# A change to a kernel

A Trainium2 kernel in Tile for eight cores. Each change is traced through the code before it is run; then its result is given, and at the end why.

## The inputs

From the reference program:

~~~python
kernel_name = 'mk_seq_preln_d1_jaxref_r4_edf942'
_drawn_inputs = setup_float32
def setup_float32(seed: int=0):
    np.random.seed(seed)
    _w = jnp.asarray
    def _L0_attn_setup():
        import jax, jax.numpy as jnp
        import numpy as np
        import math
        B, S, D = (8, 512, 256)
        def _trunc_normal(key, shape, fan_in, fan_out):
            std = math.sqrt(2.0 / (fan_in + fan_out))
            return jax.random.truncated_normal(key, -3.0, 3.0, shape, jnp.float32) * std
        key = jax.random.key(0)
        kx, kq, kk, kv, ko = jax.random.split(key, 5)
        return {'in_features': jax.random.normal(kx, (B, S, D), jnp.float32), 'Wq': _trunc_normal(kq, (D, D), D, D), 'Wk': _trunc_normal(kk, (D, D), D, D), 'Wv': _trunc_normal(kv, (D, D), D, D), 'Wo': _trunc_normal(ko, (D, D), D, D)}
    _L0_attn_in = _L0_attn_setup()
    def _L0_ffn_setup():
        import jax, jax.numpy as jnp
        import numpy as np
        E = 8
        D = 256
        H = 512
        TOP_K = 2
        key = jax.random.key(0)
        k_x, k_g, k_w1, k_w2 = jax.random.split(key, 4)
        B, S = (4, 512)
        inp = {'input': jax.random.normal(k_x, (B, S, D), dtype=jnp.float32), 'Wg': jax.random.normal(k_g, (D, E), dtype=jnp.float32) * 0.02, 'W1': jax.random.normal(k_w1, (E, D, H), dtype=jnp.float32) * 0.02, 'b1': jnp.zeros((E, H), dtype=jnp.float32), 'W2': jax.random.normal(k_w2, (E, H, D), dtype=jnp.float32) * 0.02, 'b2': jnp.zeros((E, D), dtype=jnp.float32)}
        return inp
    _L0_ffn_in = _L0_ffn_setup()
    _d = {'L0_attn_in_features': _L0_attn_in['in_features'], 'L0_attn_Wq': _L0_attn_in['Wq'], 'L0_attn_Wk': _L0_attn_in['Wk'], 'L0_attn_Wv': _L0_attn_in['Wv'], 'L0_attn_Wo': _L0_attn_in['Wo'], 'L0_ffn_Wg': _L0_ffn_in['Wg'], 'L0_ffn_W1': _L0_ffn_in['W1'], 'L0_ffn_b1': _L0_ffn_in['b1'], 'L0_ffn_W2': _L0_ffn_in['W2'], 'L0_ffn_b2': _L0_ffn_in['b2']}
    _x0 = _d['L0_attn_in_features']
    _d['L0_attn_in_features'] = jax.random.normal(jax.random.fold_in(jax.random.key(0), 1), (1, 4096, 256), dtype=_x0.dtype)
    del _x0
    return _d
def setup_float32(seed=0):
    import zlib
    import numpy as np
    out = dict(_drawn_inputs(seed))
    spreads = {'L0_ffn_b1': (0.0, 0.365), 'L0_ffn_b2': (0.0, 0.1)}
    factors = {}
    for name, (base, spread) in spreads.items():
        noise = np.random.default_rng([zlib.crc32(name.encode()), seed]).standard_normal(out[name].shape)
        drawn = base * np.exp(spread * noise) if base else spread * noise
        out[name] = jnp.asarray(drawn.astype(out[name].dtype))
    for name, factor in factors.items():
        out[name] = (out[name] * factor).astype(out[name].dtype)
    return out
def setup_inputs():
    return {k: jnp.asarray(v).astype(jnp.bfloat16) for k, v in setup_float32(0).items()}
~~~

## The kernel

This version passes the check below.

~~~python
import contextlib
import ml_dtypes
import numpy as np
import concourse.bass as bass
import concourse.tile as tile
from concourse import bass_isa, mybir
BF = mybir.dt.bfloat16
F32 = mybir.dt.float32
I32 = mybir.dt.int32
U32 = mybir.dt.uint32
ACT = mybir.ActivationFunctionType
ALU = mybir.AluOpType
AX = mybir.AxisListType
EPS = 1e-5
SCALE = 1.0 / 16.0
CAP = 56
BOUND = 70.0
def input_shard_spec():
    return {}
def kernel(tc, ins, outs):
    nc = tc.nc
    x = ins["L0_attn_in_features"][0]
    out = outs[0][0]
    pid = nc.sync.partition_id()
    p = np.arange(128)[:, None]
    mask_np = np.stack([(8 * (p % 16) + p // 16 <= 8 * np.arange(16)[None, :] + c) for c in range(8)])
    mask_tab = nc.inline_tensor(mask_np.astype(ml_dtypes.bfloat16), name="mask_tab")
    cb_np = np.concatenate(
        [
            np.eye(128),
            (p < np.arange(128)[None, :]).astype(np.float64),
            np.broadcast_to(np.arange(1, CAP + 1)[None, :], (128, CAP)),
            np.broadcast_to(np.arange(8)[None, :], (128, 8)),
        ],
        axis=1,
    )
    cb_tab = nc.inline_tensor(cb_np.astype(ml_dtypes.bfloat16), name="cb_tab")
    st = contextlib.ExitStack()
    with st:
        const = st.enter_context(tc.sbuf_pool(name="const", bufs=1))
        work = st.enter_context(tc.sbuf_pool(name="work", bufs=3))
        ptp = st.enter_context(tc.sbuf_pool(name="ptp", bufs=4))
        ps_s = st.enter_context(tc.psum_pool(name="ps_s", bufs=3))
        ps_o = st.enter_context(tc.psum_pool(name="ps_o", bufs=1))
        ps_t = st.enter_context(tc.psum_pool(name="ps_t", bufs=3))
        xq = const.tile([128, 4, 256], BF, name="xq")
        xqv = x.rearrange("(j p c) d -> p j c d", p=128, c=8)
        for js in (slice(0, 1), slice(1, 4)):
            nc.sync.dma_start(out=xq[:, js].unsqueeze(2), in_=xqv[:, js, bass.ds(pid, 1), :])
        EN = mybir.EngineType
        order = tc.manual_schedule(engines={EN.PE, EN.Pool})
        order.__enter__()
        start = tc.manual_schedule(engines={EN.PE, EN.Pool, EN.DVE, EN.Activation})
        start.__enter__()
        epst = const.tile([128, 1], F32, name="epst")
        nc.vector.memset(epst[:], EPS)
        dummy = const.tile([128, 1], F32, name="dummy")
        nc.scalar.activation(dummy[:], epst[:], ACT.Sqrt)
        cb = const.tile([128, 128 + 128 + CAP + 8], BF, name="cb")
        nc.scalar.dma_start(out=cb[:], in_=cb_tab[:, :])
        wts = {n: const.tile([128, 2, 256], BF, name=n) for n in ("Wq", "Wk", "Wv", "Wo")}
        def load_w(eng, n):
            eng.dma_start(out=wts[n][:], in_=ins["L0_attn_" + n].rearrange("(t p) d -> p t d", p=128))
        load_w(nc.scalar, "Wq")
        load_w(nc.scalar, "Wk")
        mask = const.tile([128, 16], BF, name="mask")
        nc.sync.dma_start(out=mask[:], in_=mask_tab[bass.ds(pid, 1), :, :].rearrange("o p i -> (o p) i"))
        ident = cb[:, 0:128]
        upper = cb[:, 128:256]
        iota_c = cb[:, 256:256 + CAP]
        iota8 = cb[:, 256 + CAP:264 + CAP]
        wg = const.tile([128, 2, 8], BF, name="wg")
        nc.sync.dma_start(out=wg[:], in_=ins["L0_ffn_Wg"].rearrange("(t p) e -> p t e", p=128))
        b1r = const.tile([32, 128], BF, name="b1r")
        nc.sync.dma_start(out=b1r[:], in_=ins["L0_ffn_b1"].rearrange("e (t p) -> (e t) p", p=128))
        load_w(nc.sync, "Wv")
        load_w(nc.sync, "Wo")
        w1 = const.tile([128, 8, 2, 512], BF, name="w1")
        w2 = const.tile([128, 8, 4, 256], BF, name="w2")
        w1v = ins["L0_ffn_W1"].rearrange("e (t p) h -> p e t h", p=128)
        w2v = ins["L0_ffn_W2"].rearrange("e (t p) d -> p e t d", p=128)
        xnq = [const.tile([128, 256], BF, name="xnq%d" % j) for j in range(4)]
        xnqT = [const.tile([128, 16, 2, 8], BF, name="xnqT%d" % j) for j in range(4)]
        vn = [const.tile([128, 8, 256], BF, name="vn%d" % j) for j in range(4)]
        xnT = [const.tile([128, 8, 256], BF, name="xnT%d" % j) for j in range(4)]
        qT = [const.tile([128, 2, 256], BF, name="qT%d" % h) for h in range(2)]
        res = [const.tile([128, 256], BF, name="res%d" % j) for j in range(4)]
        late = [const.tile([128, 8, 256], BF, name="late%d" % j) for j in range(4)]
        flags = const.tile([1, 8, 8], F32, name="flags")
        every = [const.tile([128, 8, 256], BF, name="every%d" % j) for j in range(4)]
        cc = st.enter_context(tc.collective(replica_groups=[list(range(8))], shared_outs=[v[:] for v in vn + xnT + every + late + [flags]], sems=17))
        mhalf = const.tile([128, 4], F32, name="mhalf")
        nc.gpsimd.memset(mhalf[:], -0.5)
        def rsqrt(y, v, n):
            ve = work.tile([128, n], F32, name="nv%d" % n)
            nc.vector.tensor_scalar(out=ve[:], in0=v, scalar1=EPS, scalar2=None, op0=ALU.add)
            nc.gpsimd.tensor_tensor(out=y, in0=ve[:], in1=mhalf[:, 0:n], op=ALU.pow)
        def ln(dst, src, js):
            n = len(js)
            stats = work.tile([128, n, 6], F32, name="stats%d" % n)
            mv = work.tile([128, n, 2], F32, name="mv%d" % n)
            rstd = work.tile([128, n], F32, name="rstd%d" % n)
            for i, j in enumerate(js):
                nc.vector.bn_stats(out=stats[:, i, :], in_=src(j))
                nc.vector.bn_aggr(out=mv[:, i, :], in_=stats[:, i, :])
            rsqrt(rstd[:], mv[:, :, 1], n)
            for i, j in enumerate(js):
                nc.vector.tensor_scalar(out=dst(j), in0=src(j), scalar1=mv[:, i, 0:1], scalar2=rstd[:, i:i + 1], op0=ALU.subtract, op1=ALU.mult)
        warm = const.tile([128, 512], BF, name="warm")
        nc.vector.memset(warm[:], 0.0)
        pw = ps_s.tile([128, 512], F32, name="pw", tag="s")
        def warm_up(n):
            for _ in range(n):
                nc.tensor.matmul(pw[:], lhsT=warm[:, 0:128], rhs=warm[:], start=True, stop=True)
        warm_up(6)
        stats = const.tile([128, 4, 6], F32, name="statsq")
        mv = const.tile([128, 4, 2], F32, name="mvq")
        std = const.tile([128, 4], F32, name="stdq")
        rstd = const.tile([128, 4], F32, name="rstdq")
        M = const.tile([128, 2, 256], BF, name="M")
        def stat(j):
            nc.vector.bn_stats(out=stats[:, j, :], in_=xq[:, j, :])
        def aggr(j):
            nc.vector.bn_aggr(out=mv[:, j, :], in_=stats[:, j, :])
        def root(js):
            nc.scalar.activation(std[:, js], mv[:, js, 1], ACT.Sqrt, bias=epst[:])
        def norm(j):
            nc.vector.tensor_scalar(out=xnq[j][:], in0=xq[:, j, :], scalar1=mv[:, j, 0:1], scalar2=rstd[:, j:j + 1], op0=ALU.subtract, op1=ALU.mult)
        def turn(j):
            pt = ps_t.tile([128, 2, 128], BF, name="ptq", tag="t")
            for a in range(2):
                nc.tensor.transpose(pt[:, a, :], xnq[j][:, 128 * a:128 * a + 128], ident)
            nc.vector.tensor_copy(xnqT[j][:].rearrange("p b k a -> p k a b"), pt[:].rearrange("p k (a b) -> p k a b", b=16))
            nc.vector.memset(xnq[j][:, 255:256], 1.0)
        def send_keys(j):
            inc = cc.remote_dma_broadcast_einops(xnT[j][:], xnqT[j][:].rearrange("p b k a -> p (b k a)"), remote_sem=cc.sems[j], repeat="R p f -> S p R f")
            cc.wait_inc(cc.sems[j], inc, acquire=[xnT[j][:]])
            inc = cc.remote_dma_broadcast_einops(
                vn[j][:], xnq[j][:], remote_sem=cc.sems[4 + j], repeat="R (a b) d -> S (R b) a d", sizes=dict(a=8, b=16)
            )
            cc.wait_inc(cc.sems[4 + j], inc, acquire=[vn[j][:]])
        def query(j):
            pt = ps_t.tile([128, 2, 128], F32, name="ptq2", tag="t")
            for a in range(2):
                for k in range(2):
                    nc.tensor.matmul(pt[:, a, :], lhsT=M[:, k, 128 * a:128 * a + 128], rhs=xnqT[j][:, :, k, :].rearrange("p b a -> p a b"), start=(k == 0), stop=(k == 1))
            nc.scalar.copy(qT[j // 2][:, :, 128 * (j % 2):128 * (j % 2) + 128], pt[:])
        pm_ = ps_t.tile([128, 2, 256], F32, name="pm_", tag="t")
        for a in range(2):
            for k in range(2):
                nc.tensor.matmul(pm_[:, a, :], lhsT=wts["Wq"][:, k, 128 * a:128 * a + 128], rhs=wts["Wk"][:, k, :], start=(k == 0), stop=(k == 1))
        warm_up(3)
        stat(0)
        aggr(0)
        root(slice(0, 1))
        stat(1)
        aggr(1)
        root(slice(1, 2))
        nc.scalar.copy(M[:], pm_[:])
        nc.scalar.activation(dummy[:], epst[:], ACT.Exp)
        for j in (0, 1):
            nc.vector.reciprocal(rstd[:, j:j + 1], std[:, j:j + 1])
            norm(j)
        for j in (0, 1):
            turn(j)
            send_keys(j)
        query(0)
        query(1)
        stat(2)
        stat(3)
        aggr(2)
        aggr(3)
        nc.vector.tensor_scalar(out=std[:, 2:4], in0=mv[:, 2:4, 1], scalar1=EPS, scalar2=None, op0=ALU.add)
        nc.gpsimd.tensor_tensor(out=rstd[:, 2:4], in0=std[:, 2:4], in1=mhalf[:, 2:4], op=ALU.pow)
        warm_up(5)
        norm(2)
        norm(3)
        wvl = const.tile([128, 2, 1], F32, name="wvl")
        wvd = const.tile([128, 2, 256], BF, name="wvd")
        Wov = const.tile([128, 2, 257], BF, name="Wov")
        WoT = const.tile([128, 2, 256], BF, name="WoT")
        b1t = const.tile([128, 32], F32, name="b1t")
        nb1 = const.tile([128, 32], F32, name="nb1")
        def make_wov0():
            ptw = ps_t.tile([128, 2, 256], BF, name="ptw", tag="t")
            for a in range(2):
                for b in range(2):
                    nc.tensor.transpose(ptw[:, a, 128 * b:128 * b + 128], wts["Wo"][:, b, 128 * a:128 * a + 128], ident)
            nc.vector.tensor_copy(WoT[:], ptw[:])
        def make_wov1():
            pt = ps_t.tile([128, 2, 256], F32, name="ptv", tag="t")
            for a in range(2):
                for k in range(2):
                    nc.tensor.matmul(pt[:, a, :], lhsT=wvd[:, k, 128 * a:128 * a + 128], rhs=WoT[:, k, :], start=(k == 0), stop=(k == 1))
            nc.vector.tensor_copy(Wov[:, :, 0:256], pt[:])
            nc.gpsimd.memset(Wov[:, 0, 256:257], 0.0)
            nc.gpsimd.tensor_copy(Wov[:, 1, 256:257], ident[:, 127:128])
            ptb = ps_t.tile([128, 32], BF, name="ptb", tag="t")
            nc.tensor.transpose(ptb[:], b1r[:], ident[:32, :32])
            nc.vector.tensor_copy(b1t[:], ptb[:])
            nc.gpsimd.tensor_scalar(out=nb1[:], in0=b1t[:], scalar1=-1.0, scalar2=None, op0=ALU.mult)
        ones = const.tile([128, 128], BF, name="ones")
        nc.gpsimd.memset(ones[:], 1.0)
        over = const.tile([128, 36], BF, name="over")
        flag = const.tile([1, 8], F32, name="flag")
        flagf = const.tile([1, 8], F32, name="flagf")
        flagi = const.tile([1, 1], I32, name="flagi")
        def check_queries(h):
            qsq = work.tile([128, 2, 256], BF, name="qsq")
            nc.gpsimd.tensor_tensor(out=qsq[:], in0=qT[h][:], in1=qT[h][:], op=ALU.mult)
            yield
            pn = ps_t.tile([128, 2], F32, name="pn", tag="t")
            for t in range(2):
                for k in range(2):
                    nc.tensor.matmul(pn[:, t:t + 1], lhsT=qsq[:, k, 128 * t:128 * t + 128], rhs=ones[:, 0:1], start=(k == 0), stop=(k == 1))
            nc.vector.tensor_scalar(out=over[:, 2 * h:2 * h + 2], in0=pn[:], scalar1=BOUND * BOUND, scalar2=None, op0=ALU.is_gt)
            yield
        def send_flags():
            pf = ps_t.tile([128, 36], F32, name="pf", tag="t")
            nc.tensor.matmul(pf[:], lhsT=ones[:], rhs=over[:], start=True, stop=True)
            nc.vector.reduce_max(flag[:, 0:1], pf[0:1, :], axis=AX.X)
            nc.gpsimd.tensor_copy(flag[:, 1:8], flag[:, 0:1].to_broadcast([1, 7]))
            inc = cc.remote_dma_broadcast_einops(flags[:], flag[:], remote_sem=cc.sems[12], repeat="R p f -> S p R f")
            cc.wait_inc(cc.sems[12], inc, acquire=[flags[:]])
        def read_flags():
            nc.gpsimd.tensor_tensor(out=flagf[:, 0:4], in0=flags[:, 0:4, 0], in1=flags[:, 4:8, 0], op=ALU.add)
            nc.gpsimd.tensor_tensor(out=flagf[:, 4:6], in0=flagf[:, 0:2], in1=flagf[:, 2:4], op=ALU.add)
            nc.gpsimd.tensor_tensor(out=flagf[:, 6:7], in0=flagf[:, 4:5], in1=flagf[:, 5:6], op=ALU.add)
            nc.gpsimd.tensor_scalar(out=flagi[:], in0=flagf[:, 6:7], scalar1=0.0, scalar2=None, op0=ALU.is_gt)
        OT = [const.tile([128, 2, 256], BF, name="OT%d" % h) for h in range(2)]
        o = {}
        marks = {}
        def qk(h, g):
            c0 = max(0, 16 * (g - 16 * h))
            diag = g >= 16 * h
            if g == 0:
                o[h] = [ps_o.tile([128, 256], F32, name="oacc%d" % d, tag="o%d" % d) for d in range(2)]
            s = ps_s.tile([128, 2, 256], F32, name="s")
            for gi in range(2):
                a, b = divmod(g + gi, 8)
                for k in range(2):
                    mm = nc.tensor.matmul(s[:, gi, c0:], lhsT=xnT[a][:].rearrange("p r (b f) -> p (r b) f", f=16)[:, :, 8 * k + b], rhs=qT[h][:, k, c0:], start=(k == 0), stop=(k == 1))
                    marks.setdefault((h, g), mm)
            pT = ptp.tile([128, 2, 256], BF, name="pT")
            nc.scalar.activation(pT[:, :, c0:], s[:, :, c0:], ACT.Exp, scale=SCALE)
            if diag:
                for gi in range(2):
                    cs = c0 + 16 * gi
                    with tc.high_priority() if h == 1 else contextlib.nullcontext():
                        nc.vector.tensor_mul(pT[:, gi, cs:cs + 16], pT[:, gi, cs:cs + 16], mask[:])
            return pT
        def pv(h, g, pT):
            c0 = max(0, 16 * (g - 16 * h))
            diag = g >= 16 * h
            last = 14
            for gi in range(2):
                cs = c0 + (16 * gi if diag else 0)
                for d in range(2):
                    nc.tensor.matmul(o[h][d][:, cs:], lhsT=vn[(g + gi) // 8][:, (g + gi) % 8, 128 * d:128 * d + 128], rhs=pT[:, gi, cs:], start=(g + gi == 0), stop=(g == last and gi == 1))
            if g == last:
                nc.vector.tensor_copy(OT[h][:, 0, :], o[h][0][:])
                nc.scalar.copy(OT[h][:, 1, :], o[h][1][:])
        x2 = [const.tile([128, 2, 256], F32, name="x2_%d" % h) for h in range(2)]
        xn2 = [const.tile([128, 2, 256], BF, name="xn2_%d" % h) for h in range(2)]
        G = [const.tile([128, 2, 8, CAP], BF, name="G%d" % h) for h in range(2)]
        ST = [const.tile([128, 2, 4, 128], BF, name="ST%d" % h) for h in range(2)]
        Y = const.tile([128, 4, 2, 256], BF, name="Y")
        htb = [const.tile([128, 4, 2, 64], BF, name="ht%d" % i) for i in range(8)]
        Gsb = [const.tile([128, 4, 2, 64], BF, name="Gs%d" % i) for i in range(4)]
        xg = [const.tile([128, 2, 4, 4, CAP], BF, name="xg%d" % h) for h in range(2)]
        def route_stages(h):
            v = {}
            def project(t):
                pt = ps_t.tile([128, 257], F32, name="pj", tag="t")
                for k in range(2):
                    nc.tensor.matmul(pt[:], lhsT=OT[h][:, k, 128 * t:128 * t + 128], rhs=Wov[:, k, :], start=(k == 0), stop=(k == 1))
                rs = work.tile([128, 1], F32, name="rs")
                nc.vector.reciprocal(rs[:], pt[:, 256:257])
                nc.vector.scalar_tensor_tensor(out=x2[h][:, t, :], in0=pt[:, 0:256], scalar=rs[:], in1=xq[:, 2 * h + t, :], op0=ALU.mult, op1=ALU.add)
                if t == 1:
                    ln(lambda j: xn2[h][:, j, :], lambda j: x2[h][:, j, :], [0, 1])
            def transposes():
                pt = ps_t.tile([128, 2, 2, 128], BF, name="ptx", tag="t")
                for t in range(2):
                    for k in range(2):
                        nc.tensor.transpose(pt[:, k, t, :], xn2[h][:, t, 128 * k:128 * k + 128], ident)
                v["xT"] = work.tile([128, 2, 2, 128], BF, name="xT")
                nc.vector.tensor_copy(v["xT"][:], pt[:])
            def logits():
                pl = ps_t.tile([128, 2, 8], F32, name="pl", tag="t")
                for t in range(2):
                    for k in range(2):
                        nc.tensor.matmul(pl[:, t, :], lhsT=v["xT"][:, k, t, :], rhs=wg[:, k, :], start=(k == 0), stop=(k == 1))
                lg = pl
                m8 = work.tile([128, 2, 8], F32, name="m8")
                i8 = work.tile([128, 2, 8], U32, name="i8")
                for t in range(2):
                    nc.vector.max(out=m8[:, t, :], in_=lg[:, t, :])
                    nc.vector.max_index(out=i8[:, t, :], in_max=m8[:, t, :], in_values=lg[:, t, :])
                oh = work.tile([128, 2, 2, 8], F32, name="oh")
                for t in range(2):
                    nc.vector.tensor_tensor(out=oh[:, t], in0=iota8.unsqueeze(1).to_broadcast([128, 2, 8]), in1=i8[:, t, 0:2].unsqueeze(2).to_broadcast([128, 2, 8]), op=ALU.is_equal)
                mk = work.tile([128, 2, 8], BF, name="mk")
                nc.vector.tensor_add(mk[:], oh[:, :, 0, :], oh[:, :, 1, :])
                v.update(m8=m8, oh=oh, mk=mk)
            def slots():
                pp = ps_t.tile([128, 2, 8], F32, name="pp", tag="t")
                nc.tensor.matmul(pp[:], lhsT=upper, rhs=v["mk"][:], start=True, stop=True)
                pm = work.tile([128, 2, 8], BF, name="pm")
                nc.vector.scalar_tensor_tensor(out=pm[:], in0=pp[:], scalar=1.0, in1=v["mk"][:], op0=ALU.add, op1=ALU.mult)
                nc.gpsimd.tensor_scalar(out=over[:, 4 + 16 * h:20 + 16 * h], in0=pm[:].rearrange("p t e -> p (t e)"), scalar1=float(CAP), scalar2=None, op0=ALU.is_gt)
                m8, oh = v["m8"], v["oh"]
                dl = work.tile([128, 2], F32, name="dl")
                nc.vector.tensor_sub(dl[:], m8[:, :, 1], m8[:, :, 0])
                z = work.tile([128, 2], F32, name="z")
                nc.scalar.activation(z[:], dl[:], ACT.Exp)
                s1 = work.tile([128, 2], F32, name="s1")
                s2 = work.tile([128, 2], F32, name="s2")
                nc.vector.tensor_scalar(out=s1[:], in0=z[:], scalar1=1.0, scalar2=None, op0=ALU.add)
                nc.vector.reciprocal(s1[:], s1[:])
                nc.vector.tensor_mul(s2[:], s1[:], z[:])
                v.update(s1=s1, s2=s2)
                for t in range(2):
                    nc.vector.tensor_tensor(out=G[h][:, t], in0=iota_c.unsqueeze(1).to_broadcast([128, 8, CAP]), in1=pm[:, t].unsqueeze(2).to_broadcast([128, 8, CAP]), op=ALU.is_equal)
            def scores():
                oh = v["oh"]
                scb = work.tile([128, 2, 8], BF, name="scb")
                sa = work.tile([128, 2, 8], F32, name="sa")
                sb = work.tile([128, 2, 8], F32, name="sb")
                nc.gpsimd.tensor_tensor(out=sa[:], in0=oh[:, :, 0, :], in1=v["s1"][:].unsqueeze(2).to_broadcast([128, 2, 8]), op=ALU.mult)
                nc.gpsimd.tensor_tensor(out=sb[:], in0=oh[:, :, 1, :], in1=v["s2"][:].unsqueeze(2).to_broadcast([128, 2, 8]), op=ALU.mult)
                nc.gpsimd.tensor_tensor(out=scb[:], in0=sa[:], in1=sb[:], op=ALU.add)
                v["scb"] = scb
                v["Gs"] = []
                for t in range(2):
                    Gs = Gsb[2 * h + t]
                    Gv = G[h][:, t].rearrange("p (k u) c -> p k u c", u=2)
                    sv = scb[:, t].rearrange("p (k u) -> p k u", u=2)
                    for u in range(2):
                        nc.gpsimd.tensor_tensor(out=Gs[:, :, u ^ t, 0:CAP], in0=Gv[:, :, u, :], in1=sv[:, :, u:u + 1].to_broadcast([128, 4, CAP]), op=ALU.mult)
                        nc.gpsimd.tensor_copy(Gs[:, :, u ^ t, CAP:CAP + 2], sv[:, :, u:u + 1].to_broadcast([128, 4, 2]))
                    v["Gs"].append(Gs)
            def gather(t):
                for k in range(2):
                    pg = ps_s.tile([128, 4, 2, CAP], F32, name="pg", tag="s")
                    nc.tensor.matmul(pg[:], lhsT=xn2[h][:, t, 128 * k:128 * k + 128], rhs=G[h][:, t], start=True, stop=True)
                    dst = xg[h][:, k, :, 0:4:3, :] if t == 0 else xg[h][:, k, :, 1:3, :]
                    nc.scalar.copy(dst, pg[:])
            def scatter(t):
                ptS = ps_t.tile([128, 4, 128], BF, name="ptS", tag="t")
                for k in range(4):
                    nc.tensor.transpose(ptS[:, k, :], v["Gs"][t][:, k].rearrange("p u c -> p (u c)"), ident)
                nc.scalar.copy(ST[h][:, t], ptS[:])
            def urgent(f, *args):
                with tc.high_priority():
                    f(*args)
            return v, [
                lambda: urgent(project, 0), lambda: urgent(project, 1), lambda: urgent(transposes), lambda: urgent(logits), lambda: urgent(slots), scores,
                lambda: gather(0), lambda: gather(1), lambda: scatter(0), lambda: scatter(1),
            ]
        po, hts = {}, {}
        for z in htb + Gsb:
            nc.gpsimd.memset(z[:], 0.0)
        nc.gpsimd.memset(Y[:], 0.0)
        b2v = ins["L0_ffn_b2"].rearrange("(o k t) d -> o k t d", o=1, t=2)
        for t in range(2):
            nc.sync.dma_start(out=Y[64 * t + CAP + 1:64 * t + CAP + 2, :, 0, :], in_=b2v[:, :, t, :])
            nc.sync.dma_start(out=Y[64 * t + CAP + 1:64 * t + CAP + 2, :, 1, :], in_=b2v[:, :, 1 - t, :])
        def up(i):
            h, e = divmod(i, 8)
            k, u = divmod(e, 2)
            ht = htb[e]
            ph = ps_s.tile([128, 4, 2, CAP], F32, name="ph", tag="s")
            for m in range(4):
                for d in range(2):
                    nc.tensor.matmul(ph[:, m], lhsT=w1[:, e, d, 128 * m:128 * m + 128], rhs=xg[h][:, d, k, 2 * u:2 * u + 2, :], start=(d == 0), stop=(d == 1))
            nc.vector.tensor_tensor(out=ht[:, :, :, 0:CAP], in0=ph[:], in1=nb1[:, 4 * e:4 * e + 4].unsqueeze(2).unsqueeze(3).to_broadcast([128, 4, 2, CAP]), op=ALU.max)
            hts[i] = ht
        def b1_slots():
            for e in range(8):
                nc.gpsimd.tensor_copy(htb[e][:, :, :, CAP:CAP + 1], b1t[:, 4 * e:4 * e + 4].unsqueeze(2).unsqueeze(3).to_broadcast([128, 4, 2, 1]))
        def down(i):
            h, e = divmod(i, 8)
            k, u = divmod(e, 2)
            py = ps_t.tile([128, 256], F32, name="py", tag="t")
            for m in range(4):
                nc.tensor.matmul(py[:], lhsT=hts[i][:, m].rearrange("p t c -> p (t c)"), rhs=w2[:, e, m, :], start=(m == 0), stop=(m == 3))
            nc.scalar.copy(Y[0:CAP + 1, k, u, :], py[0:CAP + 1, :])
            nc.scalar.copy(Y[64:65 + CAP, k, 1 - u, :], py[64:65 + CAP, :])
        def combine(h, k):
            if k == 0:
                po[h] = [ps_o.tile([128, 256], F32, name="po%d" % t, tag="o%d" % t) for t in range(2)]
            for t in range(2):
                nc.tensor.matmul(po[h][t][:], lhsT=ST[h][:, t, k, :], rhs=Y[:, k, t, :], start=(k == 0), stop=(k == 3))
            if k == 3:
                for t in range(2):
                    j = 2 * h + t
                    nc.vector.tensor_add(res[j][:], po[h][t][:], x2[h][:, t, :])
                    inc = cc.remote_dma_broadcast_einops(every[j][:], res[j][:], remote_sem=cc.sems[8 + j], repeat="R p d -> S p R d")
                    cc.wait_inc(cc.sems[8 + j], inc, acquire=[every[j][:]])
                    nc.sync.dma_start(out=ov[j], in_=every[j][:])
        ov = out.rearrange("(j p c) d -> j p c d", p=128, c=8)
        pairs = [(0, g) for g in range(0, 16, 2)] + [(1, g) for g in (0, 2, 4, 16, 6, 18, 8, 20, 10, 22, 24, 12, 26, 28, 30, 14)]
        rA = route_stages(0)[1]
        rB = route_stages(1)[1]
        chk = [check_queries(h) for h in range(2)]
        hooks = {
            1: [lambda: query(2), lambda: query(3)], 3: [make_wov0], 5: [make_wov1], 6: [lambda: next(chk[0])], 7: [lambda: next(chk[1]), b1_slots], 11: [lambda: next(chk[0]), lambda: next(chk[1])],
            9: rA[0:2], 13: rA[2:3], 14: rA[3:4], 16: rA[4:6], 18: rA[6:7], 20: rA[7:8],
        }
        LOOK = 3
        pts = {i: qk(*pairs[i]) for i in range(LOOK)}
        for j in (2, 3):
            turn(j)
            send_keys(j)
        nc.vector.tensor_copy(wvl[:], wts["Wv"][:, :, 255:256])
        for k in range(2):
            nc.vector.tensor_scalar(out=wvd[:, k, :], in0=wts["Wv"][:, k, :], scalar1=wvl[:, k, :], scalar2=None, op0=ALU.subtract)
        for i in range(len(pairs)):
            if i + LOOK < len(pairs):
                pts[i + LOOK] = qk(*pairs[i + LOOK])
            pv(*pairs[i], pts.pop(i))
            for f in hooks.get(i, []):
                f()
            if i == 1:
                start.__exit__(None, None, None)
        for e in range(8):
            for dd in (nc.sync.dma_start(out=w1[:, e], in_=w1v[:, e]), nc.sync.dma_start(out=w2[:, e], in_=w2v[:, e])):
                tc.add_manual_dep(dd.ins, marks[(1, 6)].ins.name, mybir.DependencyInfo(mybir.DependencyClass.Sync, mybir.DependencyReason.DATA), reason="weights after the exchange")
        steps = [
            [(up, 0)], rB[0:2], [(up, 1)], rA[8:9], [(down, 0)], [(up, 2)], rA[9:10], [(down, 1)], [(up, 3)], [(down, 2)], [(combine, 0, 0)],
            [(up, 4)], rB[2:3], [(down, 3)], [(up, 5)], rB[3:4], [(down, 4)], [(combine, 0, 1)], [(up, 6)], [(down, 5)], rB[4:6], [(up, 7)], [(down, 6)], [(combine, 0, 2)], rB[6:8],
            [(down, 7)], [(up, 8)], [(combine, 0, 3)], [(up, 9)], rB[8:9], [(down, 8)], rB[9:10],
            [(up, 10)], [(down, 9)], [send_flags], [(up, 11)], [(down, 10)], [(combine, 1, 0)], [(up, 12)], [(down, 11)], [(up, 13)], [(down, 12)], [(combine, 1, 1)], [read_flags],
            [(up, 14)], [(down, 13)], [(up, 15)], [(down, 14)], [(combine, 1, 2)], [(down, 15)], [(combine, 1, 3)],
        ]
        for f in sum(steps, []):
            if isinstance(f, tuple):
                f[0](*f[1:])
            else:
                f()
        order.__exit__(None, None, None)
        def safe_half(h, sl, sl1):
            mneg = sl1.tile([128, 16], F32, name="mneg")
            nc.vector.tensor_scalar(out=mneg[:], in0=mask[:], scalar1=1.0, scalar2=1e30, op0=ALU.subtract, op1=ALU.mult)
            mx = sl1.tile([128, 256], F32, name="mx")
            mall = sl1.tile([128, 256], F32, name="mall")
            oo = [ps_o.tile([128, 256], F32, name="so%d" % d, tag="o%d" % d) for d in range(2)]
            def masked(g):
                c0 = max(0, 16 * (g - 16 * h))
                a, b = divmod(g, 8)
                s = ps_s.tile([128, 256], F32, name="sx", tag="s")
                for k in range(2):
                    nc.tensor.matmul(s[:, c0:], lhsT=xnT[a][:].rearrange("p r (b f) -> p (r b) f", f=16)[:, :, 8 * k + b], rhs=qT[h][:, k, c0:], start=(k == 0), stop=(k == 1))
                sd = sl.tile([128, 256], F32, name="sd")
                nc.vector.tensor_copy(sd[:, c0:], s[:, c0:])
                if g >= 16 * h:
                    nc.vector.tensor_add(sd[:, c0:c0 + 16], sd[:, c0:c0 + 16], mneg[:])
                return c0, sd
            last = 16 * h + 15
            for g in range(last + 1):
                c0, sd = masked(g)
                if g == 0:
                    nc.vector.tensor_copy(mx[:], sd[:])
                else:
                    nc.vector.tensor_max(mx[:, c0:], mx[:, c0:], sd[:, c0:])
            nc.gpsimd.partition_all_reduce(mall[:], mx[:], 128, bass_isa.ReduceOp.max)
            for g in range(last + 1):
                c0, sd = masked(g)
                nc.vector.tensor_sub(sd[:, c0:], sd[:, c0:], mall[:, c0:])
                pT = sl.tile([128, 256], BF, name="pTx")
                nc.scalar.activation(pT[:, c0:], sd[:, c0:], ACT.Exp, scale=SCALE)
                for d in range(2):
                    nc.tensor.matmul(oo[d][:, c0:], lhsT=vn[g // 8][:, g % 8, 128 * d:128 * d + 128], rhs=pT[:, c0:], start=(g == 0), stop=(g == last))
            for d in range(2):
                nc.vector.tensor_copy(OT[h][:, d, :], oo[d][:])
            v, r = route_stages(h)
            for f in r[0:6]:
                f()
            pts = ps_t.tile([8, 2, 128], BF, name="ptsx", tag="t")
            for t in range(2):
                nc.tensor.transpose(pts[:, t, :], v["scb"][:, t, :], ident)
            b2 = sl1.tile([8, 256], BF, name="b2")
            nc.sync.dma_start(out=b2[:], in_=ins["L0_ffn_b2"][:, :])
            scT = sl1.tile([8, 2, 128], BF, name="scT")
            nc.vector.tensor_copy(scT[:], pts[:])
            scf = sl1.tile([128, 2, 8], F32, name="scf")
            nc.vector.tensor_copy(scf[:], v["scb"][:])
            for t in range(2):
                pb = ps_t.tile([128, 256], F32, name="pb", tag="t")
                nc.tensor.matmul(pb[:], lhsT=scT[:, t, :], rhs=b2[:], start=True, stop=True)
                nc.vector.tensor_add(x2[h][:, t, :], x2[h][:, t, :], pb[:])
            for e in range(8):
                ht = sl.tile([128, 4, 256], BF, name="htx")
                for m in range(4):
                    ph = ps_s.tile([128, 256], F32, name="phx", tag="s")
                    for d in range(2):
                        nc.tensor.matmul(ph[:], lhsT=w1[:, e, d, 128 * m:128 * m + 128], rhs=v["xT"][:, d].rearrange("p t q -> p (t q)"), start=(d == 0), stop=(d == 1))
                    nc.scalar.activation(ht[:, m, :], ph[:], ACT.Relu, bias=b1t[:, 4 * e + m:4 * e + m + 1])
                for t in range(2):
                    py = ps_t.tile([128, 256], F32, name="pyx", tag="t")
                    for m in range(4):
                        nc.tensor.matmul(py[:], lhsT=ht[:, m, 128 * t:128 * t + 128], rhs=w2[:, e, m, :], start=(m == 0), stop=(m == 3))
                    nc.vector.scalar_tensor_tensor(out=x2[h][:, t, :], in0=py[:], scalar=scf[:, t, e:e + 1], in1=x2[h][:, t, :], op0=ALU.mult, op1=ALU.add)
            for t in range(2):
                j = 2 * h + t
                rx = sl1.tile([128, 256], BF, name="rx%d" % t)
                nc.vector.tensor_copy(rx[:], x2[h][:, t, :])
                inc = cc.remote_dma_broadcast_einops(late[j][:], rx[:], remote_sem=cc.sems[13 + j], repeat="R p d -> S p R d")
                cc.wait_inc(cc.sems[13 + j], inc, acquire=[late[j][:]])
                nc.sync.dma_start(out=ov[j], in_=late[j][:])
        unsafe = nc.values_load(flagi[:], min_val=0, max_val=1)
        with tc.If(unsafe == 1):
            with tc.sbuf_pool(name="sl", bufs=3) as sl, tc.sbuf_pool(name="sl1", bufs=1) as sl1:
                for h in range(2):
                    safe_half(h, sl, sl1)
~~~

## The check

Each version is built for the chip and then run in the instruction-level simulator with its race detector on. The run must end, and the outputs must be finite and agree with the reference within bounds. A version can fail by a data race, a semaphore race, a deadlock, NaN or inf, wrong values, a read of memory that it has not written, or a refusal by the build. The simulator fills memory that was never written with NaN and refuses most reads of bytes that still belong to an earlier tile. Tile gives a tile its slot at its first write; tiles of one tag take their slots in the order in which the code first writes them, while other ready work may be reordered; a deadlock over slots is found when the kernel is built.

## Change 1, to the kernel above

~~~diff
--- before.py
+++ after.py
@@ -54,8 +54,7 @@
         start.__enter__()
         epst = const.tile([128, 1], F32, name="epst")
         nc.vector.memset(epst[:], EPS)
-        dummy = const.tile([128, 1], F32, name="dummy")
-        nc.scalar.activation(dummy[:], epst[:], ACT.Sqrt)
+        nc.scalar.preload_act_table_set("natural_log_exp_and_others")
         cb = const.tile([128, 128 + 128 + CAP + 8], BF, name="cb")
         nc.scalar.dma_start(out=cb[:], in_=cb_tab[:, :])
         wts = {n: const.tile([128, 2, 256], BF, name=n) for n in ("Wq", "Wk", "Wv", "Wo")}
@@ -89,12 +88,10 @@
         flags = const.tile([1, 8, 8], F32, name="flags")
         every = [const.tile([128, 8, 256], BF, name="every%d" % j) for j in range(4)]
         cc = st.enter_context(tc.collective(replica_groups=[list(range(8))], shared_outs=[v[:] for v in vn + xnT + every + late + [flags]], sems=17))
-        mhalf = const.tile([128, 4], F32, name="mhalf")
-        nc.gpsimd.memset(mhalf[:], -0.5)
         def rsqrt(y, v, n):
             ve = work.tile([128, n], F32, name="nv%d" % n)
-            nc.vector.tensor_scalar(out=ve[:], in0=v, scalar1=EPS, scalar2=None, op0=ALU.add)
-            nc.gpsimd.tensor_tensor(out=y, in0=ve[:], in1=mhalf[:, 0:n], op=ALU.pow)
+            nc.scalar.activation(ve[:], v, ACT.Ln, bias=epst[:])
+            nc.scalar.activation(y, ve[:], ACT.Exp, scale=-0.5)
         def ln(dst, src, js):
             n = len(js)
             stats = work.tile([128, n, 6], F32, name="stats%d" % n)
@@ -123,7 +120,8 @@
         def aggr(j):
             nc.vector.bn_aggr(out=mv[:, j, :], in_=stats[:, j, :])
         def root(js):
-            nc.scalar.activation(std[:, js], mv[:, js, 1], ACT.Sqrt, bias=epst[:])
+            nc.scalar.activation(std[:, js], mv[:, js, 1], ACT.Ln, bias=epst[:])
+            nc.scalar.activation(rstd[:, js], std[:, js], ACT.Exp, scale=-0.5)
         def norm(j):
             nc.vector.tensor_scalar(out=xnq[j][:], in0=xq[:, j, :], scalar1=mv[:, j, 0:1], scalar2=rstd[:, j:j + 1], op0=ALU.subtract, op1=ALU.mult)
         def turn(j):
@@ -157,9 +155,7 @@
         aggr(1)
         root(slice(1, 2))
         nc.scalar.copy(M[:], pm_[:])
-        nc.scalar.activation(dummy[:], epst[:], ACT.Exp)
         for j in (0, 1):
-            nc.vector.reciprocal(rstd[:, j:j + 1], std[:, j:j + 1])
             norm(j)
         for j in (0, 1):
             turn(j)
@@ -170,8 +166,7 @@
         stat(3)
         aggr(2)
         aggr(3)
-        nc.vector.tensor_scalar(out=std[:, 2:4], in0=mv[:, 2:4, 1], scalar1=EPS, scalar2=None, op0=ALU.add)
-        nc.gpsimd.tensor_tensor(out=rstd[:, 2:4], in0=std[:, 2:4], in1=mhalf[:, 2:4], op=ALU.pow)
+        root(slice(2, 4))
         warm_up(5)
         norm(2)
         norm(3)
@@ -296,10 +291,12 @@
                 i8 = work.tile([128, 2, 8], U32, name="i8")
                 for t in range(2):
                     nc.vector.max(out=m8[:, t, :], in_=lg[:, t, :])
+                for t in range(2):
                     nc.vector.max_index(out=i8[:, t, :], in_max=m8[:, t, :], in_values=lg[:, t, :])
                 oh = work.tile([128, 2, 2, 8], F32, name="oh")
-                for t in range(2):
-                    nc.vector.tensor_tensor(out=oh[:, t], in0=iota8.unsqueeze(1).to_broadcast([128, 2, 8]), in1=i8[:, t, 0:2].unsqueeze(2).to_broadcast([128, 2, 8]), op=ALU.is_equal)
+                nc.vector.tensor_tensor(
+                    out=oh[:], in0=iota8.unsqueeze(1).unsqueeze(1).to_broadcast([128, 2, 2, 8]), in1=i8[:, :, 0:2].unsqueeze(3).to_broadcast([128, 2, 2, 8]), op=ALU.is_equal
+                )
                 mk = work.tile([128, 2, 8], BF, name="mk")
                 nc.vector.tensor_add(mk[:], oh[:, :, 0, :], oh[:, :, 1, :])
                 v.update(m8=m8, oh=oh, mk=mk)
@@ -345,7 +342,7 @@
                     pg = ps_s.tile([128, 4, 2, CAP], F32, name="pg", tag="s")
                     nc.tensor.matmul(pg[:], lhsT=xn2[h][:, t, 128 * k:128 * k + 128], rhs=G[h][:, t], start=True, stop=True)
                     dst = xg[h][:, k, :, 0:4:3, :] if t == 0 else xg[h][:, k, :, 1:3, :]
-                    nc.scalar.copy(dst, pg[:])
+                    (nc.vector.tensor_copy if k == 0 and (t or not h) else nc.scalar.copy)(dst, pg[:])
             def scatter(t):
                 ptS = ps_t.tile([128, 4, 128], BF, name="ptS", tag="t")
                 for k in range(4):
@@ -406,7 +403,7 @@
         chk = [check_queries(h) for h in range(2)]
         hooks = {
             1: [lambda: query(2), lambda: query(3)], 3: [make_wov0], 5: [make_wov1], 6: [lambda: next(chk[0])], 7: [lambda: next(chk[1]), b1_slots], 11: [lambda: next(chk[0]), lambda: next(chk[1])],
-            9: rA[0:2], 13: rA[2:3], 14: rA[3:4], 16: rA[4:6], 18: rA[6:7], 20: rA[7:8],
+            8: rA[0:2], 12: rA[2:3], 13: rA[3:4], 15: rA[4:6], 17: rA[6:7], 18: rA[7:8], 19: rA[8:9], 20: rA[9:10], 21: [lambda: up(0)], 22: [lambda: up(1)],
         }
         LOOK = 3
         pts = {i: qk(*pairs[i]) for i in range(LOOK)}
@@ -428,7 +425,7 @@
             for dd in (nc.sync.dma_start(out=w1[:, e], in_=w1v[:, e]), nc.sync.dma_start(out=w2[:, e], in_=w2v[:, e])):
                 tc.add_manual_dep(dd.ins, marks[(1, 6)].ins.name, mybir.DependencyInfo(mybir.DependencyClass.Sync, mybir.DependencyReason.DATA), reason="weights after the exchange")
         steps = [
-            [(up, 0)], rB[0:2], [(up, 1)], rA[8:9], [(down, 0)], [(up, 2)], rA[9:10], [(down, 1)], [(up, 3)], [(down, 2)], [(combine, 0, 0)],
+            [(down, 0)], rB[0:2], [(up, 2)], [(down, 1)], [(up, 3)], [(down, 2)], [(combine, 0, 0)],
             [(up, 4)], rB[2:3], [(down, 3)], [(up, 5)], rB[3:4], [(down, 4)], [(combine, 0, 1)], [(up, 6)], [(down, 5)], rB[4:6], [(up, 7)], [(down, 6)], [(combine, 0, 2)], rB[6:8],
             [(down, 7)], [(up, 8)], [(combine, 0, 3)], [(up, 9)], rB[8:9], [(down, 8)], rB[9:10],
             [(up, 10)], [(down, 9)], [send_flags], [(up, 11)], [(down, 10)], [(combine, 1, 0)], [(up, 12)], [(down, 11)], [(up, 13)], [(down, 12)], [(combine, 1, 1)], [read_flags],
~~~

### Trace

1. Hunks in order.
- (a) `dummy` and its Sqrt activation go; `nc.scalar.preload_act_table_set("natural_log_exp_and_others")` comes.
- (b) `mhalf` and its memset go; `rsqrt` becomes Ln then Exp on ScalarE, through `ve`.
- (c) `root` writes `std` by Ln and `rstd` by Exp.
- (d) The Exp on `dummy` and the two reciprocals go.
- (e) `root(slice(2, 4))` replaces the add and the Pool `pow`.
- (f) `max_index` gets its own loop; the `oh` compare becomes one 4-D instruction.
- (g) `gather` sends some PSUM copies from `pg` (tag "s") to VectorE.
- (h) Hooks move earlier; rA[8:9] and rA[9:10] go to hooks 19 and 20, `up(0)` and `up(1)` to 21 and 22.
- (i) `steps` loses those four calls and starts with `(down, 0)`.

2. Hunks (a) and (d): does anything still name `dummy`? Its only two uses were the Sqrt and Exp activations, and both are deleted. The `preload_act_table_set` call names a set that the Trainium skill lists as holding both exp and ln. The method's own body is not printed. Its argument is a set name and it takes no tensor operand, so it touches no buffer.

3. Hunk (b): does `mhalf` survive anywhere? It was read in `rsqrt` and in the `rstd[:, 2:4]` pow; both are replaced. In the new `rsqrt`, `nc.scalar.activation(ve[:], v, ACT.Ln, bias=epst[:])` reads `mv[:, :, 1]`, written by `bn_aggr`, and `epst`, written by the memset near the top. The second activation writes `rstd` with exp(-0.5 ln(var + EPS)), which is the inverse root. Values agree, because the variance plus EPS is positive and the argument of Ln is never zero. Shapes [128, 2] match between `ve`, `v` and `y`. The bias is a [128, 1] operand and the scale an immediate, both legal.

4. Hunks (c) and (e): who writes `rstd` before `norm(j)` reads it? For j = 0, `root(slice(0, 1))` writes `std[:, 0:1]` and then `rstd[:, 0:1]`; for j = 1 likewise with slice(1, 2). For j = 2 and 3, `root(slice(2, 4))` follows `aggr(2)` and `aggr(3)` and precedes `norm(2)`. Every column 0 to 3 is written under the name `rstd` before its read. Ln then Exp is a same-engine read-after-write, and Tile emits the waits. This place holds.

5. Hunk (f): the broadcast shapes. `iota8` is [128, 8]; two `unsqueeze(1)` give [128, 1, 1, 8], broadcast to [128, 2, 2, 8]. `i8[:, :, 0:2]` is [128, 2, 2], and `unsqueeze(3)` gives [128, 2, 2, 1]. Entry (t, s, e) compares e with `i8[t, s]`, the same as the two former instructions. The output `oh` is [128, 2, 2, 8]. All operands lie in SBUF from partition 0. `m8[:, 1]` is written before the second loop reads it. Nothing changes in value.

6. Hunk (g): the condition is `k == 0 and (t or not h)`. For h = 0, both t with k = 0 go to VectorE; for h = 1 only t = 1 does. VectorE may read fp32 PSUM and write bf16 SBUF. The source is [128, 4, 2, 56] and `xg[h][:, k, :, 0:4:3, :]` is [128, 4, 2, 56], since indices 0 and 3 are picked; `1:3` gives two as well. All four u positions get written across t = 0 and t = 1, so `xg` is complete after rA[7:8].

7. Hunk (h), early stages. `pairs` has 8 + 16 = 24 entries, indices 0 to 23, so hooks 21 and 22 do fire inside the loop. First trip of the route: hook 8 runs rA[0:2] = project(0), project(1). These read `OT[0]`, written in `pv(0, 14)` at index 7, and `Wov`, written in hook 5. Middle: hook 13 is logits, 15 is slots and scores, 17 and 18 are the gathers, 19 and 20 the scatters. Each follows its producer: `xT` from hook 12, `Gs` from hook 15, `xn2[0]` from hook 8. These moved reads have writers ahead of them.

8. Slot question for tag "s" (3 buffers). At i = 20, `qk(*pairs[23])` is issued, the last one. Each `s` tile is released by its Exp activation, which needs no later tile of the same tag. At i = 21, `up(0)` takes the next "s" slot as `ph`, waiting only on an earlier Exp. The Exps need `pT` slots (4), released by `pv` calls; at i = 21 the outstanding ones are 22 and 23, both of which have room. No cycle over "s" appears.

9. Hook 21 in detail: what does `up(0)` read? With i = 0: h = 0, e = 0, k = 0, u = 0. Its matmuls are `lhsT=w1[:, e, d, 128 * m:128 * m + 128], rhs=xg[h][:, d, k, 2 * u:2 * u + 2, :]`. The output passes through `nb1[:, 0:4]`, written in hook 5, to `htb[0]`, memset before the loop. `xg[0]` is full after hook 18. That leaves `w1[:, 0]`.

10. Who writes `w1[:, 0]`? The tile is made by `w1 = const.tile([128, 8, 2, 512], BF, name="w1")`. The only write in the printed code is `nc.sync.dma_start(out=w1[:, e], in_=w1v[:, e])`, inside `for e in range(8):`. That loop stands after the whole `for i in range(len(pairs))` loop, and no hunk moves it; the hunk just below shows it as unchanged context. Formerly `up(0)` ran from `steps`, after those DMAs. Now it runs at i = 21, before the DMA instructions exist in the traced program.

11. Could Tile still put the load first? Tile derives dependencies from access history in code order. When `up(0)` is traced, `w1` has no write, so its matmuls get no read-after-write edge. The later DMA of `w1[:, 0]` then sees a prior reader and must wait for it, which is write-after-read and the wrong direction. The manual dependency runs from the DMA to `marks[(1, 6)]`, the first matmul of pair index 12; it only delays the DMA and gives no edge from the DMA to `up(0)`. PE is also in `manual_schedule`, so its order follows the code.

12. Same for `up(1)` at i = 22: e = 1 reads `w1[:, 1]`, equally unwritten. `up(2)` onward sits in `steps`, after the loads. `w2` is read first by `(down, 0)` in `steps`, also after them, so it is sound.

13. Consequence: eight matmuls of `up(0)`, m = 0..3 by d = 0..1, load stationary operands from 2 × 512 bf16 values per partition that nothing has written. The simulator holds NaN there. The read of unwritten bytes is met before anything computed from them can travel to an output through `htb[0]`, `down(0)` and `Y`. A deadlock does not follow, since the DMA waits on the matmul but the matmul waits on nothing of the DMA.

14. Hunk (i): `steps` now has `(down, 0)` first, using `hts[0]` set at hook 21, and `(down, 1)` after it uses `hts[1]`. The combine order is unaltered.

15. Weighing: the Ln/Exp root, the 4-D compare and the VectorE copies trace clean, and the slot order closes. The certain fault, present on every schedule, is `up(0)` and `up(1)` reading `w1[:, 0]` and `w1[:, 1]` ahead of their only writer in code order. NaN in the output would be its later effect, and a builder refusal of an unplaced tile is a lesser possibility. The forecast is a read of never-written memory.

Verdict before the run: it reads memory that it has not written, or goes out of bounds (chance of passing: 3 in 100).

### Result

The version read memory that it had not written, or went out of bounds.

~~~text
concourse.bass_interp.WorkerFailure: Worker process crashed during simulation: 1 (exit code 1), 2 (exit code 1), 3 (exit code 1), 4 (exit code 1), 5 (exit code 1), 6 (exit code 1), 8 (exit code 1)
Worker 1 raised RuntimeError: Attempt to read data for sbuf tensor w1_140 (id: 16) accessed memory that's uninitialized
(The other workers' errors are in this exception's `raised`, and on stderr.)
~~~

## Trying a fix

Steps 9 to 12 found this fault: `w1_140` in Worker 1's line is the tile `w1`, which `up(0)` and `up(1)` read at hooks 21 and 22. The loads must stand before hook 21 and after `marks[(1, 6)]`, which `qk` records at i = 9.

~~~diff
--- before.py
+++ after.py
@@ -422,7 +422,8 @@
             if i == 1:
                 start.__exit__(None, None, None)
-        for e in range(8):
-            for dd in (nc.sync.dma_start(out=w1[:, e], in_=w1v[:, e]), nc.sync.dma_start(out=w2[:, e], in_=w2v[:, e])):
-                tc.add_manual_dep(dd.ins, marks[(1, 6)].ins.name, mybir.DependencyInfo(mybir.DependencyClass.Sync, mybir.DependencyReason.DATA), reason="weights after the exchange")
+            if i == 9:
+                for e in range(8):
+                    for dd in (nc.sync.dma_start(out=w1[:, e], in_=w1v[:, e]), nc.sync.dma_start(out=w2[:, e], in_=w2v[:, e])):
+                        tc.add_manual_dep(dd.ins, marks[(1, 6)].ins.name, mybir.DependencyInfo(mybir.DependencyClass.Sync, mybir.DependencyReason.DATA), reason="weights after the exchange")
         steps = [
             [(down, 0)], rB[0:2], [(up, 2)], [(down, 1)], [(up, 3)], [(down, 2)], [(combine, 0, 0)],
~~~

All 16 loads now precede hook 21 in code order, so `up(0)` and `up(1)` wait for their weights. The key `(1, 6)` is pair 12, issued by `qk` at i = 9, so its mark exists. The manual dependency of the loads is only on that earlier matmul, so it closes no cycle, and no tile is added. A fault in the moved route stages or the Ln and Exp root may still be hidden, but their writers precede their readers. Chance of passing: 88 in 100.

The patched version passed the check.

The run confirms that `w1` and `w2` loads traced at i = 9 end the failure; the patched version was not run on a chip. The patch cures the fault: the matmuls of `up(0)` and `up(1)` now wait for written weights. It gives up no part of the change, and the loads keep their wait on `marks[(1, 6)]`. By code order, any i from 10 to 20 would serve too. No run tested the change's other hunks alone.

## Why change 1 failed

Tile builds dependencies from accesses in code order, so a reader traced before a tile's first write gets no wait for it. In the passing kernel `(up, 0)` and `(up, 1)` ran from `steps`, after the DMA loop, and that order protected them.

The rule that a read of unwritten memory is refused comes from the check. A chip would be harmed as well (not run): the code lets the matmuls use SBUF bytes that are not the weights.

The trace in hindsight. Steps 10 and 11 decided it.

One step is false. Step 8 says `ph` takes its slot "waiting only on an earlier Exp". The last four tiles of tag "s" before it are `pg` (t = 1, k = 0), `pg` (t = 1, k = 1), then `s` of pairs 22 and 23. With three buffers, `ph` can take the slot of the second `pg`, released by `nc.scalar.copy`. No cycle results, and the patched version passed with this order.

Step 2 rested on the unprinted body of `preload_act_table_set`; the patched version passed with that call in place. The failing run settles step 15's doubt about a builder refusal: the build went through and the simulator objected. The trace named no second fault, and none showed.

To carry over. When a call is moved into an earlier hook, list each tile it reads and find that tile's first write in code order; Tile does not by itself order a read behind a load that is traced later, and a manual dependency that delays the load adds nothing for the reader.
